# A change to a kernel

A Trainium2 kernel in raw Bass. Each change is traced through the code before it is run; then its result is given, and at the end why.

## The inputs

From the reference program:

~~~python
kernel_name = 'mk_xattn_ffn_d1_seqx_r4_246e97'
~~~

The reference program's inputs, by name, type and shape:

~~~text
x: float32 [2, 1024, 256]
ctx_1024: float32 [2, 77, 256]
L0_xattn_Wq: float32 [256, 256]
L0_xattn_bq: float32 [256]
L0_xattn_Wk: float32 [256, 256]
L0_xattn_bk: float32 [256]
L0_ffn_Wr: float32 [256, 8]
L0_ffn_W1: float32 [8, 256, 1024]
L0_ffn_b1: float32 [8, 1024]
L0_ffn_W2: float32 [8, 1024, 256]
L0_ffn_b2: float32 [8, 256]
~~~

## The kernel

This version passes the check below. Parts that the changes do not touch are left out, as marked.

~~~python
from contextlib import ExitStack
import concourse.bass as bass
from concourse import mybir
ALU = mybir.AluOpType
ACT = mybir.ActivationFunctionType
AXX = mybir.AxisListType.X
F32 = mybir.dt.float32
F16 = mybir.dt.float16
I32 = mybir.dt.int32
P = 128
D = 256
KD = D // P
B, S = 2, 1024
CTX = 77
E, F = 8, 1024
FC = F // P
TOKENS = B * S
TILES = TOKENS // P
TPB = S // P
GT = 4
GROUPS = TILES // GT
SLOTS = (TOKENS + E * (P - 1)) // P
MIN_SLOTS = TOKENS // P
ST = SLOTS + 1
ROW = D + 4
MEAN, RSTD, PMAX = D, D + 1, D + 2
EPS = 1e-5
ATT_SCALE = 1.0 / 32.0
XS = 64.0
WS = 64.0
HS = 16.0
WE = 2 * KD * F
PIECE = 1024
PIECES = E * 4
RING = 6
FAR = 8192.0
def build(nc, x, ctx, wq, bq, wk, bk, wr, w1, b1, w2, b2, out):
    assert SLOTS >= E and (TOKENS + 1) < FAR
    with ExitStack() as stack:
        def sb(name, shape, dt=F32):
            return stack.enter_context(nc.sbuf_tensor(name, shape, dt))
        def sem(name):
            return stack.enter_context(nc.semaphore(name))
        scratch = nc.dram_tensor("token_rows", [TOKENS + 1, ROW], F32, kind="Internal").ap()
        w1_pair = sb("w1_pair", [P, E * WE], F16)
        w2_pair = sb("w2_pair", [P, E * WE], F16)
        stage = sb("stage", [P, LATE_PIECES, PIECE])
        b2_rep = sb("b2_rep", [P, E * D])
        b1_T = sb("b1_T", [P, E * FC])
        gathered = sb("gathered", [P, SLOTS * ROW])
# ... lines 51 to 54 left out
        row_onehot = gathered[:, 4416:5440].bitcast(F16).rearrange("p (t r) -> p t r", t=TILES)
# ... lines 56 to 66 left out
        before = sb("before", [P, P], F16)
        ones16 = sb("ones16", [P, P], F16)
        ones8 = sb("ones8", [P, E])
        iota_r = sb("iota_r", [P, P], F16)
        iota_s = sb("iota_s", [P, ST], I32)
        token1 = sb("token1", [P, TILES])
# ... lines 73 to 85 left out
        logit_x = sb("logit_x", [P, TILES, E])
        logits = sb("logits", [P, TILES, E])
# ... lines 88 to 106 left out
        place = gathered[:, 4224:4352]
        more = sb("more", [P, E, TILES - 1])
        extra = sb("extra", [P, E])
        last = sb("last", [P, E])
        base = sb("base", [P, E])
        pos = sb("pos", [P, TILES], I32)
        pos_row = sb("pos_row", [P, TILES], I32)
        pos_rowf = sb("pos_rowf", [P, TILES])
        pos_slot = sb("pos_slot", [P, TILES], I32)
        slot_eq = gathered[:, 0:TILES * ST].rearrange("p (t s) -> p t s", t=TILES)
        slot_token = gathered[:, 512:512 + TILES * ST // 2].bitcast(F16).rearrange("p (t s) -> p t s", t=TILES)
        done_e = sb("done_e", [1, ST, E])
        slot_ef = sb("slot_ef", [1, ST])
        slot_w = sb("slot_w", [1, ST], I32)
# ... lines 121 to 127 left out
        psum = stack.enter_context(nc.psum_tensor("psum", [P, 8, 512], F32))
        bank = [psum[:, i, :] for i in range(8)]
        ps_xT = [bank[0], bank[1]]
        ps_pT = bank[2]
        ps_sc = bank[3].rearrange("p (j c) -> p j c", j=GT)
        ps_att = psum[:, 4:4 + GT, 0:D + E]
        ps_rank = bank[6][:, 128:256]
        ps_total = bank[6][:, 256:384]
        ps_inv = bank[6][:, 384:384 + ST]
        ps_h = [[bank[0], bank[1]], [bank[2], bank[3]]]
        ps_x = [bank[4][:, 0:D], bank[6][:, 0:D]]
        ps_y = [bank[5], bank[7]]
        ctx_in, wk_in, wq_in, small_in, b1_in, b2_in = (sem(n) for n in (
            "ctx_in", "wk_in", "wq_in", "small_in", "b1_in", "b2_in"))
        x_in = [sem(f"x_in{g}") for g in range(GROUPS)]
# ... lines 143 to 145 left out
        filled, consts = sem("filled"), sem("consts")
# ... lines 147 to 150 left out
        piece_hi = sem("piece_hi")
        lo_by_dve, lo_by_pool, piece_scaled = sem("lo_by_dve"), sem("lo_by_pool"), sem("piece_scaled")
        var_ready, rstd_ready, xT_ready, xT_copied = (sem(n) for n in (
            "var_ready", "rstd_ready", "xT_ready", "xT_copied"))
        score_ready, nbias_ready, exp_ready, probs_ready, pT_ready, pT_copied, att_ready, x1_ready = (
            sem(n) for n in ("score_ready", "nbias_ready", "exp_ready", "probs_ready", "pT_ready", "pT_copied",
                             "att_ready", "x1_ready"))
        ldiff_ready, lexp_ready, rows_ready, chosen_ready, rank_ready = (sem(n) for n in (
            "ldiff_ready", "lexp_ready", "rows_ready", "chosen_ready", "rank_ready"))
        slot_ready, onehot_ready, inv_ready, index_ready, table_ready = (sem(n) for n in (
            "slot_ready", "onehot_ready", "inv_ready", "index_ready", "table_ready"))
        dve_step = sem("dve_step")
        got = [sem(f"got{i}") for i in range(AHEAD)]
        landed = sem("landed")
# ... lines 165 to 171 left out
        rows_v = scratch[1:TOKENS + 1, :].rearrange("(b p j) r -> b p j r", b=B, p=P)
        out_rows = out.rearrange("b s d -> (b s) d")
        def place_of(i):
            return i % RING if i < EARLY_PIECES else i - EARLY_PIECES
        def before_in_place(i):
            return max((n for n in range(i) if place_of(n) == place_of(i)), default=None)
        def piece_views(i):
            at = place_of(i)
            place = (stage[:, at, :] if at < LATE_PIECES
                     else b2_rep[:, (at - LATE_PIECES) * PIECE:(at - LATE_PIECES + 1) * PIECE])
            e, kind = divmod(i, 4)
            if kind < 2:
                src = w1[e, kind * P:(kind + 1) * P, :]
                at = e * WE + kind * F
                return src, place, w1_pair[:, at:at + F], w1_pair[:, at + KD * F:at + (KD + 1) * F]
            half = (kind - 2) * (F // 2)
            src = w2[e, half:half + F // 2, :].rearrange("(c p) d -> p c d", p=P)
            at = e * WE + (kind - 2) * 2 * PIECE
            pair = w2_pair[:, at:at + 2 * PIECE].rearrange("p (c t d) -> p c t d", t=2, d=D)
            return src, place.rearrange("p (c d) -> p c d", d=D), pair[:, :, 0, :], pair[:, :, 1, :]
        def wait_lo(engine, i):
            by_pool = sum(1 for n in range(i + 1) if n in POOL_PIECES)
            if by_pool:
                engine.wait_ge(lo_by_pool, by_pool)
            if i + 1 - by_pool:
                engine.wait_ge(lo_by_dve, i + 1 - by_pool)
        STATS = [("x", g) for g in range(GROUPS)] + [("x1", g) for g in range(GROUPS)]
        seq_of = {key: n for n, key in enumerate(STATS)}
        block = stack.enter_context(nc.Block())
        def slot_offsets(table, engine, width):
            _, values = nc.values_load_multi_w_load_instructions(
                table[0:1, 0:ST], engines=[engine], min_val=0, max_val=(E - 1) * width,
                skip_runtime_bounds_check_because="the table is clamped to the last expert where it is written")
            return values[:SLOTS], values[SLOTS]
        def steps_in_use(engine, in_use, step, last_step):
            def from_step(s):
                if s + 1 == SLOTS:
                    last_step(s)
                    return
                with engine.If(in_use > s + 1):
                    step(s)
                    from_step(s + 1)
                with engine.Else():
                    last_step(s)
            for s in range(MIN_SLOTS - 1):
                step(s)
            from_step(MIN_SLOTS - 1)
        @block.sync
        def _(sp):
            def load_x(g):
                b, i = divmod(g, TPB // GT)
                sp.dma_start(rows[:, g * GT:(g + 1) * GT, 0:D], x_v[b, i]).then_inc(x_in[g], 16)
            sp.dma_start(wk_sb, wk.rearrange("(k p) d -> p k d", p=P)).then_inc(wk_in, 16)
            sp.dma_start(ctx_sb[:, :, 0:D], ctx.rearrange("b c d -> c b d")).then_inc(ctx_in, 16)
            sp.dma_start(wq_sb, wq.rearrange("(k p) d -> p k d", p=P)).then_inc(wq_in, 16)
            load_x(0)
            sp.dma_start(wr_sb[:, :, :], wr.rearrange("(k p) e -> p k e", p=P)).then_inc(small_in, 16)
            with nc.allow_non_contiguous_dma(reason="two bias vectors of 256 elements"):
                sp.dma_start(bk_sb[:, :], bk.rearrange("(k p) -> p k", p=P)).then_inc(small_in, 16)
                sp.dma_start(bq_sb[:, :], bq.rearrange("(k p) -> p k", p=P)).then_inc(small_in, 16)
            sp.dma_start(b1_sb, b1.rearrange("e (c p) -> (e c) p", p=P)).then_inc(b1_in, 16)
            def load_piece(i):
                if before_in_place(i) is not None:
                    wait_lo(sp, before_in_place(i))
                src, dst, _, _ = piece_views(i)
                sp.dma_start(dst, src).then_inc(piece_in[place_of(i)], 16)
            def store_rows(b):
                sp.wait_ge(rows_ready, b + 1)
                sp.dma_start(rows_v[b], rows[:, b * TPB:(b + 1) * TPB, :]).then_inc(rows_out[b], 16)
            def relay(s):
                sp.wait_ge(got[s % AHEAD], 16 * (s // AHEAD + 1))
                sp.sem_inc(landed, 1)
            for i in range(PIECES):
                load_piece(i)
                if i < GROUPS - 1:
                    load_x(i + 1)
                if i == RING:
                    sp.wait_ge(filled, 1)
                    sp.dma_start(scratch[0:1, :], zero_row[:, :]).then_inc(zero_out, 16)
                if i == STORE_AT:
                    store_rows(0)
            sp.dma_start(b2_rep[:, :], b2.rearrange("e d -> (e d)").partition_broadcast(P)).then_inc(b2_in, 16)
            store_rows(1)
            for s in range(SLOTS):
                relay(s)
        @block.gpsimd
        def _(pool):
            pool.memset(zero_row[:, :], 0.0)
            pool.memset(ident[:, :], 0.0)
# ... lines 261 to 267 left out
            pool.affine_select(out=ident[:, :], in_=ident[:, :], pattern=[[-1, P]], compare_op=ALU.not_equal,
                               fill=1.0, base=0, channel_multiplier=1).then_inc(consts, 1)
            pool.affine_select(out=before[:, :], in_=before[:, :], pattern=[[1, P]], compare_op=ALU.is_gt,
                               fill=0.0, base=0, channel_multiplier=-1)
# ... lines 272 to 284 left out
            def split(n):
                for _ in range(min(n, len(pieces))):
                    i = pieces.pop(0)
                    _, st, hi, lo = piece_views(i)
                    pool.wait_ge(piece_hi, i + 1)
                    pool.tensor_tensor(lo, st, hi, ALU.subtract).then_inc(lo_by_pool, 1)
            for n, (_, g) in enumerate(STATS):
                pool.wait_ge(var_ready, n + 1)
                pool.tensor_tensor(rows[:, g * GT:(g + 1) * GT, RSTD], rows[:, g * GT:(g + 1) * GT, RSTD],
                                   neg_half[:, :], ALU.pow).then_inc(rstd_ready, 1)
                split(SPLIT_POOL[n])
            def gather(s):
                pool.indirect_dma_start(
                    out=gathered[:, s * ROW:(s + 1) * ROW], out_offset=None, in_=scratch[:, :],
                    in_offset=bass.IndirectOffsetOnAxis(ap=from_row[:, s:s + 1], axis=0),
                    bounds_check=TOKENS, oob_is_err=False).then_inc(got[s % AHEAD], 16)
            pool.wait_ge(index_ready, 2)
            pool.wait_ge(zero_out, 16)
            for b in range(B):
                pool.wait_ge(rows_out[b], 16)
            for s in range(AHEAD):
                gather(s)
            pool.wait_ge(table_ready, 1)
            _, (in_use,) = nc.values_load_multi_w_load_instructions(
                slot_b1[0:1, SLOTS:ST], engines=[mybir.EngineType.Pool], min_val=MIN_SLOTS, max_val=SLOTS,
                skip_runtime_bounds_check_because="the number of slots is bounded by the shapes")
            def scatter(s):
                pool.wait_ge(out_ready, s + 1)
                pool.indirect_dma_start(
                    out=out_rows, out_offset=bass.IndirectOffsetOnAxis(ap=to_row[:, s:s + 1], axis=0),
                    in_=out_sb[s % 2], in_offset=None,
                    bounds_check=TOKENS - 1, oob_is_err=False).then_inc(stored[s % 2], 16)
            def step(s):
                for n in range(AHEAD + 2 * s, AHEAD + 2 * s + 2):
                    if n < SLOTS:
                        pool.wait_ge(got[n % AHEAD], 16 * (n // AHEAD))
                        gather(n)
                scatter(s)
            def last_step(s):
                scatter(s)
                for q in range(2):
                    pool.wait_ge(stored[q], 16 * ((s + 2 - q) // 2))
            steps_in_use(pool, in_use, step, last_step)
        @block.scalar
        def _(act):
            def copy_xT(g):
                act.wait_ge(xT_ready, g + 1)
                for k in range(KD):
                    ins = nc.scalar.copy(xT[g][:, k, :], ps_xT[k][:, :])
                ins.then_inc(xT_copied, 1)
            def split_hi(i):
                _, st, hi, _ = piece_views(i)
                act.wait_ge(piece_in[place_of(i)], 16 * sum(place_of(n) == place_of(i) for n in range(i + 1)))
                if i in POOL_PIECES:
                    nc.scalar.activation(st, st, ACT.Copy, scale=WS).then_inc(piece_scaled, 1)
                    act.wait_ge(piece_scaled, POOL_PIECES.index(i) + 1)
                    nc.scalar.activation(hi, st, ACT.Copy).then_inc(piece_hi, 1)
                    return
                nc.scalar.activation(hi, st, ACT.Copy, scale=WS).then_inc(piece_hi, 1)
            todo = list(range(PIECES))
            def split(n):
                for _ in range(min(n, len(todo))):
                    split_hi(todo.pop(0))
            act.wait_ge(setup_T, 1)
            nc.scalar.copy(wkT[:, 0, :], bank[0][:, 0:D])
            nc.scalar.copy(wkT[:, 1, :], bank[1][:, 0:D])
            for b in range(B):
                nc.scalar.copy(ctxT[:, :, b * CTX:(b + 1) * CTX],
                               bank[2][:, b * 2 * CTX:(b + 1) * 2 * CTX].rearrange("p (k c) -> p k c", k=KD))
            act.wait_ge(setup_T, 2)
            nc.scalar.copy(b1_T[:, :], bank[3][:, 0:E * FC]).then_inc(setup_TC, 1)
            act.wait_ge(setup_k, 1)
            act.wait_ge(small_in, 48)
            for k in range(KD):
                ins = nc.scalar.activation(kT[:, k, :], bank[5][:, k * B * CTX:(k + 1) * B * CTX], ACT.Identity,
# ... lines 360 to 362 left out
            split(SPLIT_ACT[0])
            act.wait_ge(setup_q, 1)
            for k in range(KD):
                nc.scalar.copy(qkT[:, k, :, 0:CTX], bank[7][:, k * B * CTX:(k + 1) * B * CTX]
                               .rearrange("p (b c) -> p b c", b=B))
            nc.scalar.copy(qbias[:, :], bank[6][:, 0:B * CTX]).then_inc(setup_qC, 1)
            act.wait_ge(ctx_wr_ready, 1)
            nc.scalar.copy(ctx_sb[:, :, D:D + E], bank[5][0:CTX, 0:B * E].rearrange("c (b e) -> c b e", e=E)
                           ).then_inc(ctx_wr_copied, 1)
            def exps(g):
                act.wait_ge(nbias_ready, g + 1)
                if g:
                    act.wait_ge(pT_ready, g)
                for j in range(GT):
                    ins = nc.scalar.activation(probs[:, j, 0:CTX], scaled[:, j, :], ACT.Exp,
                                               bias=nbias[:, j:j + 1], scale=ATT_SCALE,
                                               accum_out=ssum[:, g * GT + j:g * GT + j + 1])
                ins.then_inc(exp_ready, 1)
            def copy_pT(g):
                act.wait_ge(pT_ready, g + 1)
                if g:
                    act.wait_ge(att_ready, g)
                nc.scalar.copy(probsT[0:CTX, :], ps_pT[0:CTX, :]).then_inc(pT_copied, 1)
            def logit_exp(b):
                act.wait_ge(ldiff_ready, b + 1)
                nc.scalar.activation(lexp[:, :, :], lscaled[:, :, :], ACT.Exp).then_inc(lexp_ready, 1)
            split(SPLIT_ACT[1])
# ... lines 390 to 395 left out
                split(SPLIT_ACT[3])
                if g == 2:
                    logit_exp(0)
            split(len(todo) - LATE_PIECES)
            logit_exp(1)
            def x_high(s):
                q = s % 2
                act.wait_ge(fT_ready, s + 1)
                if s >= 2:
                    act.wait_ge(mm1_ready, 2 * s - 2)
                nc.scalar.activation(x_hi[q], ps_x[q], ACT.Copy, scale=XS).then_inc(xhi_ready, 1)
            def gelus(s, half):
                q = s % 2
                act.wait_ge(mm1_ready, 2 * s + half + 1)
                if s >= 1:
                    act.wait_ge(hlo_ready, 2 * s - 1 + half)
                for c in range(half * 4, half * 4 + 4):
                    ins = nc.scalar.activation(h[:, c * P:(c + 1) * P], ps_h[q][half][:, (c % 4) * P:(c % 4 + 1) * P],
                                               ACT.Gelu, bias=b1_T[:, bass.ds(b1_at[s] + c, 1)],
                                               scale=1.0 / (XS * WS))
                ins.then_inc(gelu_ready, 1)
            act.wait_ge(chosen_ready, 2)
            nc.scalar.activation(nbias[:, 0:1], nbias[:, 1:2], ACT.Gelu)
            act.wait_ge(table_ready, 1)
            b1_at, in_use = slot_offsets(slot_b1, mybir.EngineType.Activation, FC)
            x_high(0)
            x_high(1)
            gelus(0, 0)
            def step(s):
                gelus(s, 1)
                if s + 2 < SLOTS:
                    x_high(s + 2)
                gelus(s + 1, 0)
                split(1)
            steps_in_use(act, in_use, step, lambda s: gelus(s, 1))
        @block.tensor
        def _(pe):
            def mm(o, lhsT, rhs, start, stop):
                return nc.tensor.matmul(o, lhsT, rhs, start=start, stop=stop)
            def transposes(g):
                pe.wait_ge(x_in[g], 16)
                if g:
                    pe.wait_ge(xT_copied, g)
# ... lines 439 to 457 left out
            pe.wait_ge(b1_in, 16)
            nc.tensor.transpose(bank[3][:, 0:E * FC], b1_sb, ident[0:E * FC, 0:E * FC]).then_inc(setup_T, 1)
            pe.wait_ge(small_in, 48)
            for k in range(KD):
# ... lines 462 to 486 left out
            def scores(g):
                b = g * GT // TPB
                pe.wait_ge(xT_copied, g + 1)
                if g:
                    pe.wait_ge(nbias_ready, g)
                for j in range(GT):
                    for k in range(KD):
                        ins = mm(ps_sc[:, j, 0:CTX + E], xT[g][:, k, j * P:(j + 1) * P], qkT[:, k, b, :],
                                 k == 0, k == KD - 1)
                ins.then_inc(score_ready, 1)
            def probs_T(g):
                pe.wait_ge(probs_ready, g + 1)
                if g:
                    pe.wait_ge(pT_copied, g)
                for j in range(GT):
                    ins = nc.tensor.transpose(ps_pT[0:CTX, j * P:(j + 1) * P], probs[:, j, 0:CTX], ident[:, :])
                ins.then_inc(pT_ready, 1)
            def attend(g):
                b = g * GT // TPB
                pe.wait_ge(pT_copied, g + 1)
                if g:
                    pe.wait_ge(x1_ready, g)
                for j in range(GT):
                    ins = mm(ps_att[:, j, :], probsT[0:CTX, j * P:(j + 1) * P], ctx_sb[:, b, :], True, True)
                ins.then_inc(att_ready, 1)
            pe.wait_ge(setup_qC, 1)
            pe.wait_ge(ctx_wr_copied, 1)
# ... lines 514 to 524 left out
            chosen_all = chosen[:, :, :].rearrange("p e t -> p (e t)")
            mm(ps_rank, before[:, :], chosen_all, True, True)
            mm(ps_total, ones16[:, :], chosen_all, True, True).then_inc(rank_ready, 1)
            pe.wait_ge(slot_ready, 1)
            for t in range(TILES):
                pe.wait_ge(onehot_ready, t + 1)
                ins = mm(ps_inv, row_onehot[:, t, :], slot_token[:, t, :], t == 0, t == TILES - 1)
            ins.then_inc(inv_ready, 1)
            def slot_T(s):
                q = s % 2
                pe.wait_ge(xs_ready, s + 1)
                if s >= 2:
                    pe.wait_ge(xlo_ready, s - 1)
                for k in range(KD):
                    ins = nc.tensor.transpose(ps_x[q][:, k * P:(k + 1) * P], xs[q][:, k * P:(k + 1) * P], ident[:, :])
                ins.then_inc(fT_ready, 1)
            def w1_at(at, lo, k, c):
                return w1_pair[:, bass.ds(at + (lo * KD * F + k * F + c * P), P)]
            def w2_at(at, c, n):
                return w2_pair[:, bass.ds(at + c * 2 * D, n * D)]
            def addresses(after, this, c):
                if after is not None:
                    for k in range(KD):
                        for lo in range(2):
                            pe.lower_ap(w1_at(after, lo, k, c), for_matmul_weights=True)
                if this is not None:
                    pe.lower_ap(w2_at(this, c - 1, 2))
# ... lines 552 to 565 left out
            def layer2(s, c):
# ... lines 567 to 575 left out
                if c == FC - 1:
                    ins.then_inc(mm2_ready, 1)
            pe.wait_ge(table_ready, 1)
            w_at, in_use = slot_offsets(slot_w, mybir.EngineType.PE, WE)
            slot_T(0)
# ... lines 581 to 584 left out
            def step(s):
                for c in range(FC + 1):
                    addresses(w_at[s + 1] if c < FC else None, w_at[s] if c else None, c)
                    if c < FC:
                        layer1(s + 1, c)
                    if c == 1 and s + 2 < SLOTS:
                        slot_T(s + 2)
                    if c:
                        layer2(s, c - 1)
            def last_step(s):
                for c in range(FC):
                    addresses(None, w_at[s], c + 1)
                    layer2(s, c)
            steps_in_use(pe, in_use, step, last_step)
        @block.vector
        def _(dve):
            steps = [0]
            def link(ins):
                steps[0] += 1
                ins.then_inc(dve_step, 1)
                dve.wait_ge(dve_step, steps[0])
            def split_lo(i):
                _, st, hi, lo = piece_views(i)
                dve.wait_ge(piece_hi, i + 1)
                nc.vector.scalar_tensor_tensor(lo, st, WS, hi, ALU.mult, ALU.subtract
                                               ).then_inc(lo_by_dve, 1)
            todo = [i for i in range(PIECES) if i not in POOL_PIECES]
            def split(n):
                for _ in range(min(n, len(todo))):
                    split_lo(todo.pop(0))
            def stats_of(g):
                for j in range(GT):
                    ins = nc.vector.bn_stats(stats[:, j, :], rows[:, g * GT + j, 0:D])
                link(ins)
                for j in range(GT):
                    ins = nc.vector.bn_aggr(rows[:, g * GT + j, MEAN:MEAN + 2], stats[:, j, :])
                link(ins)
                nc.vector.tensor_scalar(rows[:, g * GT:(g + 1) * GT, RSTD], rows[:, g * GT:(g + 1) * GT, RSTD],
                                        EPS, None, ALU.add).then_inc(var_ready, 1)
            def scale_scores(g):
                cols = slice((g * GT // TPB) * CTX, (g * GT // TPB + 1) * CTX)
                dve.wait_ge(score_ready, g + 1)
                dve.wait_ge(rstd_ready, seq_of["x", g] + 1)
                if g:
                    dve.wait_ge(exp_ready, g)
                for j in range(GT):
                    t = g * GT + j
                    ins = nc.vector.scalar_tensor_tensor(scaled[:, j, :], ps_sc[:, j, 0:CTX],
                                                         rows[:, t, RSTD:RSTD + 1], qbias[:, cols],
                                                         ALU.mult, ALU.add)
                nc.vector.tensor_copy(logit_x[:, g * GT:(g + 1) * GT, :], ps_sc[:, :, CTX:CTX + E])
                link(ins)
                link(nc.vector.reduce_max(smax[:, :], scaled, AXX))
                nc.vector.tensor_scalar(nbias[:, :], smax[:, :], -ATT_SCALE, None, ALU.mult).then_inc(nbias_ready, 1)
            def normalise(g):
                dve.wait_ge(exp_ready, g + 1)
                link(nc.vector.reciprocal(rsum[:, :], ssum[:, g * GT:(g + 1) * GT]))
                nc.vector.tensor_tensor(probs[:, :, 0:CTX], probs[:, :, 0:CTX],
                                        rsum[:, :].unsqueeze(2).to_broadcast([P, GT, CTX]), ALU.mult
                                        ).then_inc(probs_ready, 1)
            def add_attention(g):
                dve.wait_ge(att_ready, g + 1)
                dve.wait_ge(xT_ready, g + 1)
                tiles = slice(g * GT, (g + 1) * GT)
                nc.vector.tensor_tensor(logits[:, tiles, :], ps_att[:, :, D:D + E], logit_x[:, tiles, :], ALU.add)
                nc.vector.tensor_tensor(rows[:, tiles, 0:D], ps_att[:, :, 0:D], rows[:, tiles, 0:D], ALU.add
                                        ).then_inc(x1_ready, 1)
                dve.wait_ge(x1_ready, g + 1)
            def route(b):
                tiles = slice(b * TPB, (b + 1) * TPB)
                link(nc.vector.reduce_max(lmax[:, :], logits[:, tiles, :], AXX))
                link(nc.vector.tensor_tensor(ldiff[:, :, :], logits[:, tiles, :],
                                             lmax[:, :].unsqueeze(2).to_broadcast([P, TPB, E]), ALU.subtract))
                link(nc.vector.scalar_tensor_tensor(lrev[:, :, :], ldiff[:, :, :], 0.0,
                                                    rev[:, :].unsqueeze(1).to_broadcast([P, TPB, E]),
                                                    ALU.is_equal, ALU.mult))
                link(nc.vector.reduce_max(lrmax[:, :], lrev[:, :, :], AXX))
                nc.vector.tensor_tensor(chosen[:, :, tiles].rearrange("p e t -> p t e"), lrev[:, :, :],
                                        lrmax[:, :].unsqueeze(2).to_broadcast([P, TPB, E]),
                                        ALU.is_equal).then_inc(chosen_ready, 1)
            def scale_logits(b):
                tiles = slice(b * TPB, (b + 1) * TPB)
                dve.wait_ge(rstd_ready, seq_of["x1", (b + 1) * TPB // GT - 1] + 1)
                if b:
                    dve.wait_ge(lexp_ready, b)
                nc.vector.tensor_tensor(lscaled[:, :, :], ldiff[:, :, :],
                                        rows[:, tiles, RSTD:RSTD + 1].to_broadcast([P, TPB, E]),
                                        ALU.mult).then_inc(ldiff_ready, 1)
            def largest_prob(b):
                tiles = slice(b * TPB, (b + 1) * TPB)
                dve.wait_ge(lexp_ready, b + 1)
                link(nc.vector.reduce_sum(lsum[:, :], lexp[:, :, :], AXX))
                nc.vector.reciprocal(rows[:, tiles, PMAX], lsum[:, :]).then_inc(rows_ready, 1)
            nc.vector.memset(rows[:, :, PMAX:ROW], 0.0)
            dve.wait_ge(consts, 2)
# ... lines 680 to 691 left out
                                         bank[4][:, 0:E].unsqueeze(1).to_broadcast([P, KD, E]), ALU.add))
            nc.vector.tensor_copy(qkT[:, :, :, CTX:CTX + E], wr_sb[:, :, :].unsqueeze(2).to_broadcast([P, KD, B, E])
                                  ).then_inc(wr_centred, 1)
            for g in range(GROUPS):
                dve.wait_ge(x_in[g], 16)
                stats_of(g)
            split(SPLIT_DVE[0])
            for g in range(GROUPS):
                if g == 0:
                    dve.wait_ge(setup_qC, 1)
                scale_scores(g)
                split(SPLIT_DVE[1])
                if g:
                    add_attention(g - 1)
                    stats_of(g - 1)
                normalise(g)
                split(SPLIT_DVE[2])
                if g == 2:
                    route(0)
                    scale_logits(0)
                    split(1)
                    largest_prob(0)
            split(SPLIT_DVE[3])
            add_attention(GROUPS - 1)
            route(1)
            stats_of(GROUPS - 1)
            split(len(todo) - LATE_PIECES)
            dve.wait_ge(rank_ready, 1)
            link(nc.vector.tensor_tensor_scan(upto[:, :], not_first[:, :], ps_total, 0.0, ALU.mult, ALU.add))
            counts = upto[:, :].rearrange("p (e t) -> p e t", e=E)[:, :, TILES - 1:TILES]
            link(nc.vector.tensor_tensor(more[:, :, :], counts.to_broadcast([P, E, TILES - 1]),
                                         steps128[:, :].unsqueeze(1).to_broadcast([P, E, TILES - 1]), ALU.is_gt))
            nc.vector.tensor_tensor(place[:, :], upto[:, :], ps_total, ALU.subtract)
            scale_logits(1)
            link(nc.vector.reduce_sum(extra[:, :], more[:, :, :], AXX))
            largest_prob(1)
            link(nc.vector.tensor_tensor_scan(last[:, :], ones8[:, :], extra[:, :], 0.0, ALU.add, ALU.add))
            link(nc.vector.tensor_tensor(base[:, :], last[:, :], extra[:, :], ALU.subtract))
            link(nc.vector.tensor_scalar(base[:, :], base[:, :], float(P), -float(P), ALU.mult, ALU.add))
            link(nc.vector.tensor_tensor(place[:, :], place[:, :], ps_rank, ALU.add))
            place3 = place[:, :].rearrange("p (e t) -> p e t", e=E)
            link(nc.vector.tensor_tensor(place3, place3, base[:, :].unsqueeze(2).to_broadcast([P, E, TILES]), ALU.add))
            link(nc.vector.tensor_tensor(place3, place3, chosen[:, :, :], ALU.mult))
            with nc.allow_low_precision(reason="a sum of integers below 2^24, one of them not zero"):
                link(nc.vector.reduce_sum(pos[:, :], place3.rearrange("p e t -> p t e"), AXX))
            nc.vector.tensor_scalar(pos_row[:, :], pos[:, :], P - 1, None, ALU.bitwise_and)
            link(nc.vector.tensor_scalar(pos_slot[:, :], pos[:, :], P.bit_length() - 1, None, ALU.logical_shift_right))
            nc.vector.tensor_copy(pos_rowf[:, :], pos_row[:, :])
            link(nc.vector.tensor_tensor(slot_eq[:, :, :], iota_s[:, :].unsqueeze(1).to_broadcast([P, TILES, ST]),
                                         pos_slot[:, :].unsqueeze(2).to_broadcast([P, TILES, ST]), ALU.is_equal))
            nc.vector.tensor_tensor(slot_token[:, :, :], slot_eq[:, :, :],
                                    token1[:, :].unsqueeze(2).to_broadcast([P, TILES, ST]), ALU.mult
                                    ).then_inc(slot_ready, 1)
            for t in range(TILES):
                nc.vector.tensor_scalar(row_onehot[:, t, :], iota_r[:, :], pos_rowf[:, t:t + 1], None, ALU.is_equal
                                        ).then_inc(onehot_ready, 1)
            link(nc.vector.tensor_tensor(done_e[:, :, :], last[0:1, :].unsqueeze(1).to_broadcast([1, ST, E]),
                                         iota_s[0:1, :].unsqueeze(2).to_broadcast([1, ST, E]), ALU.is_le))
            link(nc.vector.reduce_sum(slot_ef[:, :], done_e[:, :, :], AXX))
            for table, width in ((slot_w, WE), (slot_b1, FC), (slot_b2, D)):
                nc.vector.tensor_scalar(table[:, 0:SLOTS], slot_ef[:, 0:SLOTS], float(E - 1), float(width),
                                        ALU.min, ALU.mult)
                ins = nc.vector.tensor_copy(table[:, SLOTS:ST], last[0:1, E - 1:E])
            ins.then_inc(table_ready, 1)
            dve.wait_ge(inv_ready, 1)
            nc.vector.tensor_copy(from_row[:, :], ps_inv).then_inc(index_ready, 1)
            link(nc.vector.tensor_scalar(empty[:, :], ps_inv, 0.0, FAR, ALU.is_equal, ALU.mult))
            nc.vector.scalar_tensor_tensor(to_row[:, :], ps_inv, -1.0, empty[:, :], ALU.add, ALU.add
                                           ).then_inc(index_ready, 1)
            def col(s, c, n=1):
                return gathered[:, s * ROW + c:s * ROW + c + n]
            def slot_norm(s):
                dve.wait_ge(landed, s + 1)
                if s >= 2:
                    dve.wait_ge(fT_ready, s - 1)
                nc.vector.tensor_scalar(xs[s % 2], col(s, 0, D), col(s, MEAN), col(s, RSTD),
                                        ALU.subtract, ALU.mult).then_inc(xs_ready, 1)
            def x_low(s):
                dve.wait_ge(xhi_ready, s + 1)
                nc.vector.scalar_tensor_tensor(x_lo[s % 2], ps_x[s % 2], XS, x_hi[s % 2], ALU.mult, ALU.subtract
                                               ).then_inc(xlo_ready, 1)
            def h_split(s, half):
                q, part = s % 2, slice(half * F // 2, (half + 1) * F // 2)
                dve.wait_ge(gelu_ready, 2 * s + half + 1)
                if s >= 2:
                    dve.wait_ge(mm2_ready, s - 1)
                nc.vector.tensor_scalar(h_hi[q][:, part], h[:, part], HS, None, ALU.mult).then_inc(hhi_ready, 1)
                dve.wait_ge(hhi_ready, 2 * s + half + 1)
                nc.vector.scalar_tensor_tensor(h_lo[q][:, part], h[:, part], HS, h_hi[q][:, part],
                                               ALU.mult, ALU.subtract).then_inc(hlo_ready, 1)
            def finish(s):
                q = s % 2
                if s >= 1:
                    dve.wait_ge(out_ready, s)
                dve.wait_ge(mm2_ready, s + 1)
                nc.vector.scalar_tensor_tensor(y_sb[:, :], ps_y[q][:, 0:D], 1.0 / (HS * WS),
                                               b2_rep[:, bass.ds(b2_at[s], D)], ALU.mult, ALU.add).then_inc(y_half, 1)
                dve.wait_ge(y_half, s + 1)
                nc.vector.scalar_tensor_tensor(y_sb[:, :], ps_y[q][:, D:2 * D], 1.0 / (HS * WS), y_sb[:, :],
                                               ALU.mult, ALU.add).then_inc(y_ready, 1)
                dve.wait_ge(y_ready, s + 1)
                if s >= 2:
                    dve.wait_ge(stored[q], 16 * (s // 2))
                nc.vector.scalar_tensor_tensor(out_sb[q], y_sb[:, :], col(s, PMAX), col(s, 0, D),
                                               ALU.mult, ALU.add).then_inc(out_ready, 1)
            dve.wait_ge(b2_in, 16)
            dve.wait_ge(table_ready, 1)
            b2_at, in_use = slot_offsets(slot_b2, mybir.EngineType.DVE, D)
            slot_norm(0)
# ... lines 801 to 815 left out
            def last_step(s):
                h_split(s, 1)
                finish(s - 1)
                finish(s)
            steps_in_use(dve, in_use, step, last_step)
POOL_PIECES = (2, 6, 10, 14, 18, 22, 26)
SPLIT_POOL = (0, 0, 0, 3, 1, 2, 1, 0)
LATE_PIECES = 4
EARLY_PIECES = PIECES - LATE_PIECES
SPLIT_ACT = (1, 5, 3, 3)
SPLIT_DVE = (3, 2, 2, 2)
STORE_AT = 27
AHEAD = 4
_INS = ["x", "ctx_1024", "L0_xattn_Wq", "L0_xattn_bq", "L0_xattn_Wk", "L0_xattn_bk", "L0_ffn_Wr", "L0_ffn_W1",
        "L0_ffn_b1", "L0_ffn_W2", "L0_ffn_b2"]
def kernel(**inputs):
# ... lines 832 to 837 left out
    for name in _INS:
        a = _np.ascontiguousarray(inputs[name])
        arrays[f"in_{name}_dram"] = a
        args.append(nc.dram_tensor(f"in_{name}_dram", a.shape, _mybir.dt.from_np(a.dtype), kind="ExternalInput").ap())
    args.append(nc.dram_tensor("out_0_dram", (B, S, D), F32, kind="ExternalOutput").ap())
# ... lines 843 to 846 left out
~~~

## The check

Each version is built for the chip and then run in the instruction-level simulator with its race detector on. The run must end, and the outputs must be finite and agree with the reference within bounds. A version can fail by a data race, a semaphore race, a deadlock, NaN or inf, wrong values, a read of memory that it has not written, or a refusal by the build. The simulator fills memory that was never written with NaN and refuses most reads of bytes that still belong to an earlier tile.

## Change 1, to the kernel above

~~~diff
--- before.py
+++ after.py
@@ -33,6 +33,7 @@
 PIECE = 1024
 PIECES = E * 4
 RING = 6
+LATE_RING = 4
 FAR = 8192.0
 def build(nc, x, ctx, wq, bq, wk, bk, wr, w1, b1, w2, b2, out):
     assert SLOTS >= E and (TOKENS + 1) < FAR
@@ -44,7 +45,7 @@
         scratch = nc.dram_tensor("token_rows", [TOKENS + 1, ROW], F32, kind="Internal").ap()
         w1_pair = sb("w1_pair", [P, E * WE], F16)
         w2_pair = sb("w2_pair", [P, E * WE], F16)
-        stage = sb("stage", [P, LATE_PIECES, PIECE])
+        stage = sb("stage", [P, LATE_RING, PIECE])
         b2_rep = sb("b2_rep", [P, E * D])
         b1_T = sb("b1_T", [P, E * FC])
         gathered = sb("gathered", [P, SLOTS * ROW])
@@ -113,8 +114,7 @@
         pos_row = sb("pos_row", [P, TILES], I32)
         pos_rowf = sb("pos_rowf", [P, TILES])
         pos_slot = sb("pos_slot", [P, TILES], I32)
-        slot_eq = gathered[:, 0:TILES * ST].rearrange("p (t s) -> p t s", t=TILES)
-        slot_token = gathered[:, 512:512 + TILES * ST // 2].bitcast(F16).rearrange("p (t s) -> p t s", t=TILES)
+        slot_eq = gathered[:, 0:TILES * ST // 2].bitcast(F16).rearrange("p (t s) -> p t s", t=TILES)
         done_e = sb("done_e", [1, ST, E])
         slot_ef = sb("slot_ef", [1, ST])
         slot_w = sb("slot_w", [1, ST], I32)
@@ -155,10 +155,11 @@
         score_ready, nbias_ready, exp_ready, probs_ready, pT_ready, pT_copied, att_ready, x1_ready = (
             sem(n) for n in ("score_ready", "nbias_ready", "exp_ready", "probs_ready", "pT_ready", "pT_copied",
                              "att_ready", "x1_ready"))
+        logits_ready = sem("logits_ready")
         ldiff_ready, lexp_ready, rows_ready, chosen_ready, rank_ready = (sem(n) for n in (
             "ldiff_ready", "lexp_ready", "rows_ready", "chosen_ready", "rank_ready"))
-        slot_ready, onehot_ready, inv_ready, index_ready, table_ready = (sem(n) for n in (
-            "slot_ready", "onehot_ready", "inv_ready", "index_ready", "table_ready"))
+        slot_ready, onehot_ready, onehot_by_pool, inv_ready, index_ready, table_ready = (sem(n) for n in (
+            "slot_ready", "onehot_ready", "onehot_by_pool", "inv_ready", "index_ready", "table_ready"))
         dve_step = sem("dve_step")
         got = [sem(f"got{i}") for i in range(AHEAD)]
         landed = sem("landed")
@@ -172,13 +173,13 @@
         rows_v = scratch[1:TOKENS + 1, :].rearrange("(b p j) r -> b p j r", b=B, p=P)
         out_rows = out.rearrange("b s d -> (b s) d")
         def place_of(i):
-            return i % RING if i < EARLY_PIECES else i - EARLY_PIECES
+            return i % RING if i < EARLY_PIECES else (i - EARLY_PIECES) % LATE_RING
         def before_in_place(i):
             return max((n for n in range(i) if place_of(n) == place_of(i)), default=None)
         def piece_views(i):
             at = place_of(i)
-            place = (stage[:, at, :] if at < LATE_PIECES
-                     else b2_rep[:, (at - LATE_PIECES) * PIECE:(at - LATE_PIECES + 1) * PIECE])
+            place = (stage[:, at, :] if at < LATE_RING
+                     else b2_rep[:, (at - LATE_RING) * PIECE:(at - LATE_RING + 1) * PIECE])
             e, kind = divmod(i, 4)
             if kind < 2:
                 src = w1[e, kind * P:(kind + 1) * P, :]
@@ -241,19 +242,21 @@
             def relay(s):
                 sp.wait_ge(got[s % AHEAD], 16 * (s // AHEAD + 1))
                 sp.sem_inc(landed, 1)
-            for i in range(PIECES):
+            for i in range(EARLY_PIECES + LATE_RING):
                 load_piece(i)
-                if i < GROUPS - 1:
-                    load_x(i + 1)
+                if i in LOAD_X_AFTER:
+                    load_x(1 + LOAD_X_AFTER.index(i))
                 if i == RING:
                     sp.wait_ge(filled, 1)
                     sp.dma_start(scratch[0:1, :], zero_row[:, :]).then_inc(zero_out, 16)
-                if i == STORE_AT:
-                    store_rows(0)
+            store_rows(0)
+            wait_lo(sp, EARLY_PIECES - 1)
             sp.dma_start(b2_rep[:, :], b2.rearrange("e d -> (e d)").partition_broadcast(P)).then_inc(b2_in, 16)
             store_rows(1)
             for s in range(SLOTS):
                 relay(s)
+                if AHEAD - 1 <= s < AHEAD - 1 + LATE_PIECES - LATE_RING:
+                    load_piece(EARLY_PIECES + LATE_RING + s - (AHEAD - 1))
         @block.gpsimd
         def _(pool):
             pool.memset(zero_row[:, :], 0.0)
@@ -287,6 +290,8 @@
                     i = pieces.pop(0)
                     _, st, hi, lo = piece_views(i)
                     pool.wait_ge(piece_hi, i + 1)
+                    pool.tensor_scalar(st, st, WS, None, ALU.mult).then_inc(piece_scaled, 1)
+                    pool.wait_ge(piece_scaled, POOL_PIECES.index(i) + 1)
                     pool.tensor_tensor(lo, st, hi, ALU.subtract).then_inc(lo_by_pool, 1)
             for n, (_, g) in enumerate(STATS):
                 pool.wait_ge(var_ready, n + 1)
@@ -298,6 +303,10 @@
                     out=gathered[:, s * ROW:(s + 1) * ROW], out_offset=None, in_=scratch[:, :],
                     in_offset=bass.IndirectOffsetOnAxis(ap=from_row[:, s:s + 1], axis=0),
                     bounds_check=TOKENS, oob_is_err=False).then_inc(got[s % AHEAD], 16)
+            pool.wait_ge(slot_ready, 1)
+            for t in range(DVE_ONEHOTS, TILES):
+                pool.tensor_scalar(row_onehot[:, t, :], iota_r[:, :], pos_rowf[:, t:t + 1], token1[:, t:t + 1],
+                                   ALU.is_equal, ALU.mult).then_inc(onehot_by_pool, 1)
             pool.wait_ge(index_ready, 2)
             pool.wait_ge(zero_out, 16)
             for b in range(B):
@@ -319,6 +328,8 @@
                     if n < SLOTS:
                         pool.wait_ge(got[n % AHEAD], 16 * (n // AHEAD))
                         gather(n)
+                if s % 2 == 0:
+                    split(1)
                 scatter(s)
             def last_step(s):
                 scatter(s)
@@ -335,13 +346,8 @@
             def split_hi(i):
                 _, st, hi, _ = piece_views(i)
                 act.wait_ge(piece_in[place_of(i)], 16 * sum(place_of(n) == place_of(i) for n in range(i + 1)))
-                if i in POOL_PIECES:
-                    nc.scalar.activation(st, st, ACT.Copy, scale=WS).then_inc(piece_scaled, 1)
-                    act.wait_ge(piece_scaled, POOL_PIECES.index(i) + 1)
-                    nc.scalar.activation(hi, st, ACT.Copy).then_inc(piece_hi, 1)
-                    return
                 nc.scalar.activation(hi, st, ACT.Copy, scale=WS).then_inc(piece_hi, 1)
-            todo = list(range(PIECES))
+            todo = list(range(EARLY_PIECES))
             def split(n):
                 for _ in range(min(n, len(todo))):
                     split_hi(todo.pop(0))
@@ -396,7 +402,8 @@
                 split(SPLIT_ACT[3])
                 if g == 2:
                     logit_exp(0)
-            split(len(todo) - LATE_PIECES)
+            split(len(todo))
+            todo = list(range(EARLY_PIECES, PIECES))
             logit_exp(1)
             def x_high(s):
                 q = s % 2
@@ -426,7 +433,7 @@
                 if s + 2 < SLOTS:
                     x_high(s + 2)
                 gelus(s + 1, 0)
-                split(1)
+                split(2 - s % 2)
             steps_in_use(act, in_use, step, lambda s: gelus(s, 1))
         @block.tensor
         def _(pe):
@@ -525,10 +532,13 @@
             chosen_all = chosen[:, :, :].rearrange("p e t -> p (e t)")
             mm(ps_rank, before[:, :], chosen_all, True, True)
             mm(ps_total, ones16[:, :], chosen_all, True, True).then_inc(rank_ready, 1)
-            pe.wait_ge(slot_ready, 1)
+            pe.wait_ge(slot_ready, 2)
             for t in range(TILES):
-                pe.wait_ge(onehot_ready, t + 1)
-                ins = mm(ps_inv, row_onehot[:, t, :], slot_token[:, t, :], t == 0, t == TILES - 1)
+                if t < DVE_ONEHOTS:
+                    pe.wait_ge(onehot_ready, t + 1)
+                else:
+                    pe.wait_ge(onehot_by_pool, t + 1 - DVE_ONEHOTS)
+                ins = mm(ps_inv, row_onehot[:, t, :], slot_eq[:, t, :], t == 0, t == TILES - 1)
             ins.then_inc(inv_ready, 1)
             def slot_T(s):
                 q = s % 2
@@ -608,7 +618,7 @@
                 dve.wait_ge(piece_hi, i + 1)
                 nc.vector.scalar_tensor_tensor(lo, st, WS, hi, ALU.mult, ALU.subtract
                                                ).then_inc(lo_by_dve, 1)
-            todo = [i for i in range(PIECES) if i not in POOL_PIECES]
+            todo = [i for i in range(EARLY_PIECES) if i not in POOL_PIECES]
             def split(n):
                 for _ in range(min(n, len(todo))):
                     split_lo(todo.pop(0))
@@ -642,16 +652,20 @@
                 nc.vector.tensor_tensor(probs[:, :, 0:CTX], probs[:, :, 0:CTX],
                                         rsum[:, :].unsqueeze(2).to_broadcast([P, GT, CTX]), ALU.mult
                                         ).then_inc(probs_ready, 1)
+            def add_logits(g):
+                dve.wait_ge(att_ready, g + 1)
+                tiles = slice(g * GT, (g + 1) * GT)
+                nc.vector.tensor_tensor(logits[:, tiles, :], ps_att[:, :, D:D + E], logit_x[:, tiles, :], ALU.add
+                                        ).then_inc(logits_ready, 1)
             def add_attention(g):
-                dve.wait_ge(att_ready, g + 1)
                 dve.wait_ge(xT_ready, g + 1)
                 tiles = slice(g * GT, (g + 1) * GT)
-                nc.vector.tensor_tensor(logits[:, tiles, :], ps_att[:, :, D:D + E], logit_x[:, tiles, :], ALU.add)
                 nc.vector.tensor_tensor(rows[:, tiles, 0:D], ps_att[:, :, 0:D], rows[:, tiles, 0:D], ALU.add
                                         ).then_inc(x1_ready, 1)
                 dve.wait_ge(x1_ready, g + 1)
             def route(b):
                 tiles = slice(b * TPB, (b + 1) * TPB)
+                dve.wait_ge(logits_ready, (b + 1) * TPB // GT)
                 link(nc.vector.reduce_max(lmax[:, :], logits[:, tiles, :], AXX))
                 link(nc.vector.tensor_tensor(ldiff[:, :, :], logits[:, tiles, :],
                                              lmax[:, :].unsqueeze(2).to_broadcast([P, TPB, E]), ALU.subtract))
@@ -692,59 +706,62 @@
                                          bank[4][:, 0:E].unsqueeze(1).to_broadcast([P, KD, E]), ALU.add))
             nc.vector.tensor_copy(qkT[:, :, :, CTX:CTX + E], wr_sb[:, :, :].unsqueeze(2).to_broadcast([P, KD, B, E])
                                   ).then_inc(wr_centred, 1)
-            for g in range(GROUPS):
+            for g in range(2):
                 dve.wait_ge(x_in[g], 16)
                 stats_of(g)
-            split(SPLIT_DVE[0])
+                split(SPLIT_DVE[g])
             for g in range(GROUPS):
                 if g == 0:
                     dve.wait_ge(setup_qC, 1)
                 scale_scores(g)
-                split(SPLIT_DVE[1])
+                if g + 2 < GROUPS:
+                    dve.wait_ge(x_in[g + 2], 16)
+                    stats_of(g + 2)
+                split(SPLIT_DVE[2])
                 if g:
+                    add_logits(g - 1)
                     add_attention(g - 1)
                     stats_of(g - 1)
                 normalise(g)
-                split(SPLIT_DVE[2])
+                split(SPLIT_DVE[3])
                 if g == 2:
                     route(0)
                     scale_logits(0)
                     split(1)
                     largest_prob(0)
-            split(SPLIT_DVE[3])
+            split(len(todo))
+            todo = [i for i in range(EARLY_PIECES, PIECES) if i not in POOL_PIECES]
+            add_logits(GROUPS - 1)
+            route(1)
             add_attention(GROUPS - 1)
-            route(1)
-            stats_of(GROUPS - 1)
-            split(len(todo) - LATE_PIECES)
             dve.wait_ge(rank_ready, 1)
             link(nc.vector.tensor_tensor_scan(upto[:, :], not_first[:, :], ps_total, 0.0, ALU.mult, ALU.add))
+            stats_of(GROUPS - 1)
             counts = upto[:, :].rearrange("p (e t) -> p e t", e=E)[:, :, TILES - 1:TILES]
             link(nc.vector.tensor_tensor(more[:, :, :], counts.to_broadcast([P, E, TILES - 1]),
                                          steps128[:, :].unsqueeze(1).to_broadcast([P, E, TILES - 1]), ALU.is_gt))
             nc.vector.tensor_tensor(place[:, :], upto[:, :], ps_total, ALU.subtract)
+            link(nc.vector.reduce_sum(extra[:, :], more[:, :, :], AXX))
+            nc.vector.tensor_tensor(place[:, :], place[:, :], ps_rank, ALU.add)
+            link(nc.vector.tensor_tensor_scan(last[:, :], ones8[:, :], extra[:, :], 0.0, ALU.add, ALU.add))
             scale_logits(1)
-            link(nc.vector.reduce_sum(extra[:, :], more[:, :, :], AXX))
-            largest_prob(1)
-            link(nc.vector.tensor_tensor_scan(last[:, :], ones8[:, :], extra[:, :], 0.0, ALU.add, ALU.add))
-            link(nc.vector.tensor_tensor(base[:, :], last[:, :], extra[:, :], ALU.subtract))
-            link(nc.vector.tensor_scalar(base[:, :], base[:, :], float(P), -float(P), ALU.mult, ALU.add))
-            link(nc.vector.tensor_tensor(place[:, :], place[:, :], ps_rank, ALU.add))
+            link(nc.vector.scalar_tensor_tensor(base[:, :], last[:, :], -1.0, extra[:, :], ALU.add, ALU.subtract))
             place3 = place[:, :].rearrange("p (e t) -> p e t", e=E)
-            link(nc.vector.tensor_tensor(place3, place3, base[:, :].unsqueeze(2).to_broadcast([P, E, TILES]), ALU.add))
+            link(nc.vector.scalar_tensor_tensor(place3, base[:, :].unsqueeze(2).to_broadcast([P, E, TILES]), float(P),
+                                                place3, ALU.mult, ALU.add))
             link(nc.vector.tensor_tensor(place3, place3, chosen[:, :, :], ALU.mult))
             with nc.allow_low_precision(reason="a sum of integers below 2^24, one of them not zero"):
                 link(nc.vector.reduce_sum(pos[:, :], place3.rearrange("p e t -> p t e"), AXX))
-            nc.vector.tensor_scalar(pos_row[:, :], pos[:, :], P - 1, None, ALU.bitwise_and)
+            largest_prob(1)
+            link(nc.vector.tensor_scalar(pos_row[:, :], pos[:, :], P - 1, None, ALU.bitwise_and))
+            nc.vector.tensor_copy(pos_rowf[:, :], pos_row[:, :]).then_inc(slot_ready, 1)
             link(nc.vector.tensor_scalar(pos_slot[:, :], pos[:, :], P.bit_length() - 1, None, ALU.logical_shift_right))
-            nc.vector.tensor_copy(pos_rowf[:, :], pos_row[:, :])
-            link(nc.vector.tensor_tensor(slot_eq[:, :, :], iota_s[:, :].unsqueeze(1).to_broadcast([P, TILES, ST]),
-                                         pos_slot[:, :].unsqueeze(2).to_broadcast([P, TILES, ST]), ALU.is_equal))
-            nc.vector.tensor_tensor(slot_token[:, :, :], slot_eq[:, :, :],
-                                    token1[:, :].unsqueeze(2).to_broadcast([P, TILES, ST]), ALU.mult
+            nc.vector.tensor_tensor(slot_eq[:, :, :], iota_s[:, :].unsqueeze(1).to_broadcast([P, TILES, ST]),
+                                    pos_slot[:, :].unsqueeze(2).to_broadcast([P, TILES, ST]), ALU.is_equal
                                     ).then_inc(slot_ready, 1)
-            for t in range(TILES):
-                nc.vector.tensor_scalar(row_onehot[:, t, :], iota_r[:, :], pos_rowf[:, t:t + 1], None, ALU.is_equal
-                                        ).then_inc(onehot_ready, 1)
+            for t in range(DVE_ONEHOTS):
+                nc.vector.tensor_scalar(row_onehot[:, t, :], iota_r[:, :], pos_rowf[:, t:t + 1], token1[:, t:t + 1],
+                                        ALU.is_equal, ALU.mult).then_inc(onehot_ready, 1)
             link(nc.vector.tensor_tensor(done_e[:, :, :], last[0:1, :].unsqueeze(1).to_broadcast([1, ST, E]),
                                          iota_s[0:1, :].unsqueeze(2).to_broadcast([1, ST, E]), ALU.is_le))
             link(nc.vector.reduce_sum(slot_ef[:, :], done_e[:, :, :], AXX))
@@ -818,13 +835,14 @@
                 finish(s - 1)
                 finish(s)
             steps_in_use(dve, in_use, step, last_step)
-POOL_PIECES = (2, 6, 10, 14, 18, 22, 26)
-SPLIT_POOL = (0, 0, 0, 3, 1, 2, 1, 0)
-LATE_PIECES = 4
+POOL_PIECES = (2, 6, 10, 14, 18, 22, 24, 27, 30)
+SPLIT_POOL = (0, 1, 1, 1, 1, 1, 1, 0)
+LATE_PIECES = 9
 EARLY_PIECES = PIECES - LATE_PIECES
-SPLIT_ACT = (1, 5, 3, 3)
-SPLIT_DVE = (3, 2, 2, 2)
-STORE_AT = 27
+SPLIT_ACT = (1, 5, 3, 2)
+SPLIT_DVE = (1, 2, 2, 2)
+LOAD_X_AFTER = (1, 2, 3)
+DVE_ONEHOTS = 12
 AHEAD = 4
 _INS = ["x", "ctx_1024", "L0_xattn_Wq", "L0_xattn_bq", "L0_xattn_Wk", "L0_xattn_bk", "L0_ffn_Wr", "L0_ffn_W1",
         "L0_ffn_b1", "L0_ffn_W2", "L0_ffn_b2"]
~~~

### Trace

1. Hunks in order.
- `LATE_RING = 4`; `stage` becomes `[P, LATE_RING, PIECE]`, the same size as before.
- `slot_eq` becomes an F16 view of `gathered[:, 0:192]`; `slot_token` goes.
- New semaphores `logits_ready`, `onehot_by_pool`.
- `place_of` and `piece_views` use `LATE_RING`.
- SP: 27 pieces first, then `store_rows(0)`, a wait, `b2_rep`, `store_rows(1)`; five more pieces between relays.
- Pool: scales `st` itself, makes one-hots 12 to 15, and splits a piece on even steps.
- ACT: scaling branch removed; `todo` in two parts; `split(2 - s % 2)`.
- PE: `slot_ready` 2; two one-hot semaphores; rhs is `slot_eq`.
- DVE: `add_logits` taken out of `add_attention`; `stats_of(2)`, `stats_of(3)` moved; `route(1)` before `add_attention(3)`; position arithmetic reordered.
- Constants: nine late pieces, so `EARLY_PIECES` is 23.

2. Piece places. Early pieces use i % 6. Pieces 23 to 31 use places 0,1,2,3,0,1,2,3,0. Their predecessors are 18,19,20,21,23,24,25,26,27. Does each load wait for its predecessor's last reader? `wait_lo(sp, before_in_place(i))` does so: for piece 27, `lo_by_pool` 6 and `lo_by_dve` 18. Places 4 and 5 lie in `b2_rep`, last used by 22 and 17; `wait_lo(sp, EARLY_PIECES - 1)` precedes the b2 DMA. Each `lo` follows `piece_hi`, so ACT's read is covered too.

3. Pool scaling. ACT reads `st` and then increments `piece_hi`. Pool waits for that count, scales `st` in place, waits `piece_scaled` at `POOL_PIECES.index(i) + 1`, and subtracts. Both Pool operands are SBUF. Only Pool increments `piece_scaled` now. The cores are ordered by the wait.

4. Early split counts. Early Pool pieces are 2,6,10,14,18,22, and `SPLIT_POOL` sums to six. DVE has 17 early pieces: 1+2 in the statistics, 4 in each of g=0 and g=1, 4+1 in g=2, leaving piece 21 for g=3. Can DVE wait for a high half that ACT gives later? At g=0 pieces 7 and 8 need `piece_hi` 9; load 8 needs `lo` 2, issued by Pool after the second statistics. Statistics x2 is issued in g=0, so Pool's piece 6 can release load 12. At g=2 piece 20 needs load 20, hence `lo` 14, which follows x1 group 0 issued in g=1. ACT's group loop is partly left out; the printed parts show no cycle.

5. Statistics order. DVE issues x0,x1,x2,x3,x1_0,x1_1,x1_2,x1_3. That equals `STATS`, so every `seq_of` count still names the right group. `scale_scores(3)` wants `rstd_ready` 4, and x3 is issued in g=1. This closes.

6. Late stream. ACT takes 23,24 in step 0, 25 in step 1, 26,27 in 2, 28 in 3, 29,30 in 4, 31 in 5. Pool takes 24,27,30 in steps 0,2,4. SP gives `landed` 4 before load 27, which waits for `lo` 23. Load 28 waits for Pool's 24, which needs ACT's step 0 and is placed before `scatter(0)`. Load 31 waits for Pool's 27 in step 2; Pool reaches that after `scatter(1)`, which needs `out_ready` 2. No cycle appears if DVE splits one piece a step, but DVE's `step` and `layer1`'s weight waits are left out. Slot s has an expert at most s, because each expert takes at least one slot, so the deadlines are slots 5, 6 and 7.

7. One-hots. `token1` scales the one-hot instead of `slot_eq`. The largest value is 2048, which F16 holds exactly. Pool reads `pos_rowf` after `slot_ready` 1; PE reads `slot_eq` after `slot_ready` 2. Both increments come from DVE in order. PE waits t+1 on `onehot_ready` for t below 12, then 1 to 4 on `onehot_by_pool`. Pool writes columns 5184 to 5440 of `gathered`, apart from `place` at 4224 to 4352 and `slot_eq` at 0 to 192. Both pointer scalars are fp32. The gathers follow `index_ready` 2, hence `inv_ready`.

8. Position arithmetic. Base was (last - extra) * 128 - 128; now base is last - 1 - extra, and `place3` adds 128 times that. These are equal. The unlinked writes of `place` are each followed by a linked DVE instruction before `place` is read again. `pos_row` is now linked before its copy. `largest_prob(1)` waits `lexp_ready` 2 as before.

9. Logits. `add_logits(g)` waits `att_ready`, and `add_attention(g)` follows it on DVE, so its dropped wait is still met. `route` waits `logits_ready` 2 and 4, so `logits` is complete.

10. What did the old order of `add_attention(3)` and `route(1)` protect? `ps_att = psum[:, 4:4 + GT, 0:D + E]` covers banks 4 to 7, columns 0 to 263. `ps_rank = bank[6][:, 128:256]` and `ps_total = bank[6][:, 256:384]` share bank 6 with tile j=2 of group 3. Before, `route(1)` came after `dve.wait_ge(x1_ready, 4)`, so `chosen_ready` 2 meant that DVE had finished reading the attention sums.

11. Now the order is `add_logits(3)`, `route(1)`, `add_attention(3)`. The increment of `chosen_ready` to 2 fires on the last instruction of `route(1)`. PE needs `chosen` for `mm(ps_rank, before[:, :], chosen_all, True, True)`, and 2 is the count that signals it. DVE meanwhile issues `ps_att[:, :, 0:D]` + `rows`, reading bank 6, columns 0 to 255. PE writes columns 128 to 255 of that bank over values DVE has yet to read. `add_attention(3)` waits only for `xT_ready` and previous work; it does not hold PE back.

12. Does a printed wait order PE behind it? `attend(g)` waits `x1_ready, g`, so the last such wait is 3, while `add_attention(3)` makes it 4. `rank_ready` orders DVE after PE, the wrong direction. The lines just before `chosen_all` are left out; a wait there for `x1_ready` 4 would close this, but would have been redundant in the old order and would cancel the point of moving `route(1)` forward. The Trainium skill's PSUM page says that two engines on one bank × quadrant at once collide even at disjoint columns, and that nothing arbitrates. Here the columns overlap too, so residual rows for tile 14 could also be spoiled.

13. Weighing. Piece reuse, counts, one-hots and positions close on printed lines; late weights rest on lines left out. The one break on printed lines is bank 6: the early `chosen_ready` frees PE to write `ps_rank` and `ps_total` while `add_attention(3)` has yet to read `ps_att`. The race detector should report it before values are compared. The doubt is an unseen wait on PE.

Verdict before the run: it fails with a data race (chance of passing: 21 in 100).

### Result

The version failed with a data race.

~~~text
PsumBankConflict: PSUM bank conflict (core 0): PE WRITE(psum) and the earlier DVE READ(psum) both use PSUM bank 6, partitions 0-31, and nothing orders them: the earlier instruction is DVE instruction #146 and engine PE is only synchronized with DVE instructions through #145.
Prior Instruction I-9571 : DVE TensorTensor wait:S[xT_ready]>=4 out=[dt.float32@rows_set+3120:[[4160, 128], [260, 4], [1, 256]]] in=[dt.float32@psum_set+2048:[[4096, 128], [512, 4], [1, 256]], dt.float32@rows_set+3120:[[4160, 128], [260, 4], [1, 256]]] op=AluOpType.add  update:S[x1_ready]++1
Current Instruction I-2525 :  PE Matmult wait:S[consts]>=2 out=[dt.float32@psum_set+3200:[[4096, 128], [1, 128]]] in=[dt.float16@chosen_set:[[128, 128], [1, 128]], dt.float16@before_set:[[128, 128], [1, 128]]] start_tensor_calc=True stop_tensor_calc=True tile_size=(128, 128) tile_position=(0, 0) 
~~~

## Trying a fix

Steps 10 to 12 found this: PE instruction I-2525 is the `ps_rank` matmul (`psum_set+3200` is bank 6, column 128), and DVE #146 is `add_attention(3)`, whose `x1_ready` nothing makes PE await. The new place of `route(1)` set it off. A repair can use another bank for `ps_rank` and `ps_total`, or a PE wait that would undo the early ranking. Bank 0 suits: `scores(3)` already waits for ACT's `xT_copied` 4.

~~~diff
--- before.py
+++ after.py
@@ -132,6 +132,6 @@
         ps_sc = bank[3].rearrange("p (j c) -> p j c", j=GT)
         ps_att = psum[:, 4:4 + GT, 0:D + E]
-        ps_rank = bank[6][:, 128:256]
-        ps_total = bank[6][:, 256:384]
+        ps_rank = bank[0][:, 128:256]
+        ps_total = bank[0][:, 256:384]
         ps_inv = bank[6][:, 384:384 + ST]
         ps_h = [[bank[0], bank[1]], [bank[2], bank[3]]]
~~~

Both ranking matmuls leave the attention banks. DVE reads them after `rank_ready`, and its later `slot_ready` and `table_ready` hold PE back before `ps_h` reuses bank 0. `ps_inv` stays in bank 6, where `slot_ready` 2 comes after `add_attention(3)`. No count or space changes. The risk is left-out lines: another use of bank 0 near the ranking, or a late-piece wait in `layer1` or the DVE step that the first fault hid. A pass is more likely than not. Chance of passing: 74 in 100.

The patched version passed the check.

The run confirms that, with `ps_rank` and `ps_total` in `bank[0]`, the check finds no conflict and nothing else that the first fault had hidden; the patched version was not run on a chip. The patch cures the fault by separating the banks, adds no wait and keeps `route(1)` ahead of `add_attention(3)`. The hunks of the change were not tested alone.

## Why change 1 failed

The rule comes from the Trainium skill's PSUM page: a TensorE write and a VectorE read of one bank × quadrant must be ordered. In the passing kernel `add_attention(3)` ended with `dve.wait_ge(x1_ready, g + 1)` before `route(1)`, which protected the shared bank.

On a chip, the page says, hardware does not arbitrate, the run ends with status 1004 and colliding reads return wrong data.

The trace in hindsight. Steps 10 and 11 decided it, and both hold. Recounted against the code: piece predecessors, the 6 and 18 `lo` counts, 17 early DVE pieces, 192 columns of `slot_eq`, columns 5184 to 5440, and 264 columns of `ps_att`.

Step 12 left open an unseen PE wait for `x1_ready` 4; the message closes it. Steps 4 and 6 rested partly on left-out lines. The patched version keeps those streams and passed, so neither held a deadlock in the simulator.

To carry over. When a producer's signal is moved ahead of a PSUM access on the same engine, check every PSUM access of the released engine against that access, by bank × quadrant and not only by column.
